# A change to a kernel

A Trainium2 kernel in raw Bass. Each change is traced through the code before it is run; then its result is given, and at the end why.

## The inputs

The reference program's inputs, by name, type and shape:

~~~text
L0_attn_x: float32 [1, 2048, 128]
L0_attn_w: float32 [128]
L0_attn_u: float32 [128]
L0_attn_rk: float32 [128]
L0_attn_rv: float32 [128]
L0_attn_rr: float32 [128]
L0_attn_crk: float32 [128]
L0_attn_crr: float32 [128]
L0_attn_Wk: float32 [128, 128]
L0_attn_Wv: float32 [128, 128]
L0_attn_Wr: float32 [128, 128]
L0_attn_Wck: float32 [512, 128]
L0_attn_Wcv: float32 [128, 512]
L0_attn_Wcr: float32 [128, 128]
L0_attn_ln1_g: float32 [128]
L0_attn_ln1_b: float32 [128]
L0_attn_ln2_g: float32 [128]
L0_attn_ln2_b: float32 [128]
L0_ffn_Wqkv: float32 [6, 128, 3072]
L0_ffn_q_scale: float32 [6, 64]
L0_ffn_k_scale: float32 [6, 64]
L0_ffn_Wo: float32 [6, 1024, 128]
L0_ffn_ln_g: float32 [6, 128]
L0_ffn_ln_b: float32 [6, 128]
L0_ffn_W1: float32 [6, 128, 682]
L0_ffn_b1: float32 [6, 682]
L0_ffn_W2: float32 [6, 341, 128]
L0_ffn_b2: float32 [6, 128]
L1_attn_Wk: float32 [32, 128]
L1_attn_Wv: float32 [32, 128]
L1_attn_Wq: float32 [32, 128]
L1_attn_Wo: float32 [128, 32]
L1_attn_ckw: float32 [32, 4]
L1_attn_ckb: float32 [32]
L1_attn_cvw: float32 [32, 4]
L1_attn_cvb: float32 [32]
L1_attn_cqw: float32 [32, 4]
L1_attn_cqb: float32 [32]
L1_attn_mW1: float32 [32, 32]
L1_attn_mW2: float32 [32, 32]
L1_attn_aW: float32 [32, 128]
L1_attn_ab: float32 [32]
L1_attn_eW: float32 [32, 128]
L1_attn_eb: float32 [32]
L1_attn_tW: float32 [32, 128]
L1_attn_tb: float32 [32]
L1_attn_norm_g: float32 [128]
L1_attn_gW: float32 [128, 128]
L1_attn_gb: float32 [128]
L1_ffn_W1: float32 [128, 512]
L1_ffn_b1: float32 [512]
L1_ffn_A1: float32 [3, 128, 8]
L1_ffn_B1: float32 [3, 8, 512]
L1_ffn_R1: float32 [128, 3]
L1_ffn_W2: float32 [512, 128]
L1_ffn_b2: float32 [128]
L1_ffn_A2: float32 [3, 512, 8]
L1_ffn_B2: float32 [3, 8, 128]
L1_ffn_R2: float32 [512, 3]
L2_attn_w_qkv: float32 [128, 3072]
L2_attn_w_out: float32 [1024, 128]
L2_attn_b_out: float32 [128]
L2_ffn_fast_b: float32 [16, 16]
L2_ffn_w_fc: float32 [512, 128]
L2_ffn_w_proj: float32 [128, 512]
L2_ffn_u: float32 [512, 16]
L2_ffn_v: float32 [16, 128]
L2_ffn_gate: float32 []
L3_attn_qkv_w: float32 [384, 128]
L3_attn_qkv_b: float32 [384]
L3_attn_out_w: float32 [128, 128]
L3_attn_out_b: float32 [128]
L3_attn_decay_alpha: float32 [16]
L3_ffn_W1: float32 [512, 128]
L3_ffn_b1: float32 [512]
L3_ffn_W2: float32 [128, 512]
L3_ffn_b2: float32 [128]
~~~

## The kernel

This version passes the check below. Parts that the changes do not touch are left out, as marked.

~~~python
from contextlib import ExitStack
import numpy as np
import concourse.bass as bass
from concourse import mybir
ALU = mybir.AluOpType
ACT = mybir.ActivationFunctionType
AX = mybir.AxisListType
F32 = mybir.dt.float32
BF16 = mybir.dt.bfloat16
P = 128
T = 2048
CH = 512
NCH = T // CH
NB = T // P
# ... lines 15 to 18 left out
class Steps:
    def __init__(self, eng, sem):
        self.eng, self.sem, self.n = eng, sem, 0
    def __call__(self, ins):
        self.n += 1
        ins.then_inc(self.sem, 1)
        self.eng.wait_ge(self.sem, self.n)
# ... lines 26 to 39 left out
def program(nc, d, out, stages=(0, 1, 2, 3), branches="af"):
    with ExitStack() as ctx:
# ... lines 42 to 46 left out
        def S(name):
            if "_in" in name and name not in whole:
                whole[name] = ctx.enter_context(nc.semaphore(name))
            if name in whole:
                return whole[name]
            mine = named.setdefault(scope["branch"], {})
            if name not in mine:
                mine[name] = SHARED[len(mine)]
            return mine[name]
        def sb(name, shape, dt=F32):
            return ctx.enter_context(nc.sbuf_tensor(name, shape, dt))
        PS = ctx.enter_context(nc.psum_tensor("banks", [P, 8, CH], F32))
        xT = sb("xT", [P, T])
        xn = sb("xn", [P, T])
# ... lines 61 to 65 left out
        def v(name):
            return vec[:, VI[name]:VI[name] + 1]
        def ck(buf, c, n=CH):
            return buf[:, c * n:(c + 1) * n]
# ... lines 70 to 81 left out
        def store_act(act):
            for c in range(NCH):
                act.wait_ge(S("y_turned"), c + 1)
                nc.scalar.activation(xtok[:, 4 * c:4 * c + 4].rearrange("p a b -> p (a b)"), PS[:, c], ACT.Copy).then_inc(S("y_ready"), 1)
# ... lines 86 to 110 left out
        def ln_dve(n, src, xc, std, dst, bank=0, it=0, g=None, b=None):
            dve = nc.vector
            for c in range(NCH):
                dve.wait_ge(S(n + "_mean"), it * NCH + (c + 1))
                nc.vector.tensor_tensor(ck(xc, c), ck(src, c), PS[:, bank + c], ALU.subtract).then_inc(S(n + "_xc"), 1)
            for c in range(NCH):
                dve.wait_ge(S(n + "_rstd"), it * NCH + (c + 1))
                if g is None:
                    nc.vector.tensor_tensor(ck(dst, c), ck(xc, c), ck(std, c), ALU.mult).then_inc(S(n + "_out"), 1)
                else:
                    nc.vector.tensor_tensor(ck(xc, c), ck(xc, c), ck(std, c), ALU.mult).then_inc(S(n + "_xhat"), 1)
                    dve.wait_ge(S(n + "_xhat"), it * NCH + (c + 1))
                    nc.vector.tensor_scalar(ck(dst, c), ck(xc, c), g, b, ALU.mult, ALU.add).then_inc(S(n + "_out"), 1)
        def branch_end(eng, k):
            eng.drain().then_inc(S("branch_end"), 1)
            eng.wait_ge(S("branch_end"), 5 * k)
            if eng is nc.gpsimd:
                eng.sem_clear(range(SHARED[0].num, SHARED[-1].num + 1)).then_inc(S("cleared"), 1)
            eng.wait_ge(S("cleared"), k)
            eng.drain()
# ... lines 131 to 213 left out
        def lf_loads_sp(sp):
            first = bass.ds(0, 1)
# ... lines 216 to 298 left out
        def rw_pe(pe):
# ... lines 300 to 304 left out
            def centre0(c):
                pe.wait_ge(S("rw_made"), 1)
                pe.wait_ge(S("xT_ready"), c + 1)
                nc.tensor.matmul(PS[:, 4 + c], rw_iavg, ck(xT, c), start=True, stop=True).then_inc(S("ln0_xc"), 1)
# ... lines 309 to 440 left out
        def rw_act(act):
            def tables(name):
                nc.scalar.preload_act_table_set(name)
            def load(c):
                act.wait_ge(S("x_turned"), c + 1)
                nc.scalar.activation(ck(xT, c), PS[:, c], ACT.Copy).then_inc(S("xT_ready"), 1)
# ... lines 447 to 595 left out
        def rw_dve(dve):
            st = Steps(dve, S("rw_step"))
            def xhat1(c):
                dve.wait_ge(S("ln0_rstd"), c + 1)
                nc.vector.tensor_tensor(ck(xn, c), PS[:, 4 + c], ck(z_std, c), ALU.mult).then_inc(S("ln0_out"), 1)
                dve.wait_ge(S("rw_rstd1"), c + 1)
                dve.wait_ge(S("ln0_out"), c + 1)
                nc.vector.tensor_tensor(sh(rw_cur, c), ck(xn, c), ck(z_sq, c), ALU.mult).then_inc(S("rw_xh1"), 1)
# ... lines 604 to 617 left out
            def gap(c):
                if c >= 2:
                    dve.wait_ge(S("rw_share"), c - 1)
                nc.vector.tensor_tensor(rw_gap[:, c % 2], ck(rw_M, c), PS[:, BK], ALU.subtract).then_inc(S("rw_gap"), 1)
            def newer(c):
                nc.vector.tensor_tensor(rw_e2[:, c % 2], PS[:, BK], sh(rw_M, c), ALU.subtract).then_inc(S("rw_newer"), 1)
            def older(c):
                nc.vector.tensor_tensor(rw_e1[:, c % 2], ck(rw_M, c), sh(rw_M, c), ALU.subtract).then_inc(S("rw_older"), 1)
# ... lines 626 to 654 left out
            def x1(c):
                nc.vector.tensor_tensor(ck(rw_x1, c), rw_y[:, c % 2], ck(xn, c), ALU.add).then_inc(S("rw_x1"), 1)
# ... lines 657 to 681 left out
            def done(c):
                dve.wait_ge(S("rw_rv"), c + 1)
                nc.vector.tensor_tensor(ck(xT, c), ck(xT, c), rw_out[:, c % 2], ALU.add).then_inc(S("x_attn0"), 1)
# ... lines 685 to 690 left out
            nc.vector.tensor_tensor(rw_iavg, ident, avg, ALU.subtract).then_inc(S("rw_made"), 1)
# ... lines 692 to 694 left out
            nc.vector.tensor_tensor(rw_wr[:, 1], ck(rw_w, 2, P), rw_wr[:, 0], ALU.subtract).then_inc(S("rw_made"), 1)
# ... lines 696 to 803 left out
        def lf_pe(pe):
# ... lines 805 to 849 left out
            def scores(n, l, end, half):
                if half == 0:
# ... lines 852 to 859 left out
                    pe.sem_inc(S("lf_masking"), 1)
# ... lines 861 to 962 left out
        def lf_act(act):
            def block_in(n, l):
# ... lines 965 to 969 left out
                nc.scalar.activation(lf_xb[0:DH, n % 4], lf_y[0:DH, 1 + t * P:1 + (t + 1) * P], ACT.Copy).then_inc(S("lf_xb"), 1)
                nc.scalar.activation(lf_xb[DH:P, n % 4], lf_y[DH:P, t * P:(t + 1) * P], ACT.Copy).then_inc(S("lf_xb"), 1)
# ... lines 972 to 986 left out
            def keep_q(n, l):
                if n >= 2:
                    act.wait_ge(S("lf_s"), l * NB + (n - 1))
                for j in range(2):
                    act.wait_ge(S("lf_tq"), l * 2 * NB + (2 * n + j + 1))
                    nc.scalar.activation(lf_qT[n % 2][:, 4 * j:4 * j + 4].rearrange("p a b -> p (a b)"), PS[:, 6 + j], ACT.Copy, scale=8.0).then_inc(S("lf_qT"), 1)
            def keep_k(n, l):
# ... lines 994 to 996 left out
                nc.scalar.activation(lf_kT[(n + 1) % 2][:, :, 0:WIN], k[:, :, P - WIN:P], ACT.Copy, scale=lf_one[:, 0:1]).then_inc(S("lf_kT"), 1)
            def keep_v(n, l):
# ... lines 999 to 1005 left out
                nc.scalar.activation(lf_V[n % 4], PS[:, 6:8].rearrange("p a b -> p (a b)"), ACT.Copy).then_inc(S("lf_v"), 1)
# ... lines 1007 to 1010 left out
            def keep_o(n, l):
# ... lines 1012 to 1014 left out
                nc.scalar.activation(lf_OT[n % 2].rearrange("p a (w q) -> p w a q", q=2 * WIN), PS[:, 0:2].rearrange("p w (a q) -> p w a q", q=2 * WIN),
                                     ACT.Copy).then_inc(S("lf_ot"), 1)
            def shifted(c, l):
# ... lines 1018 to 1021 left out
                nc.scalar.activation(lf_xc[0:DH], ck(lf_y2[:, 1:T + 1], f)[0:DH], ACT.Copy).then_inc(S("lf_xs"), 1)
                nc.scalar.activation(lf_xc[DH:P], ck(lf_y2, f)[DH:P], ACT.Copy).then_inc(S("lf_xs"), 1)
# ... lines 1024 to 1080 left out
        def lf_dve(dve):
            st = Steps(dve, S("lf_step"))
            st(nc.vector.memset(lf_y[:, 0:1], 0.0))
            for c in range(NCH):
                nc.vector.tensor_copy(ck(lf_y[:, 1:T + 1], c), ck(xn, c)).then_inc(S("lf_y"), 1)
# ... lines 1086 to 1118 left out
            def soft(n, l):
# ... lines 1120 to 1123 left out
                nc.vector.tensor_tensor(lf_E, s, lf_st[:, 0].unsqueeze(2).broadcast_to([P, HEADS, 2 * WIN]), ALU.subtract).then_inc(S("lf_sub"), 1)
# ... lines 1125 to 1142 left out
            def centre(c, l):
                dve.wait_ge(S("lf_mean"), l * NCH + (c + 1))
                nc.vector.tensor_tensor(lf_xc, lf_xc, PS[:, 6], ALU.subtract).then_inc(S("lf_xc"), 1)
# ... lines 1146 to 1193 left out
            for c in range(NCH):
                dve.wait_ge(S("lf_y"), DEPTH * NCH + c + 1)
                nc.vector.tensor_tensor(ck(xT, c), ck(xT, c), ck(lf_y[:, 1:T + 1], c), ALU.add).then_inc(S("x_ffn0"), 1)
# ... lines 1197 to 1282 left out
        def tf_pe(L):
            def f(pe):
# ... lines 1285 to 1292 left out
                for c in range(NCH):
                    for m in range(HT):
# ... lines 1295 to 1297 left out
                        nc.tensor.matmul(PS[:, m], tf_inT[:, m], ck(xn, c), start=True, stop=True).then_inc(S(n + "hmm"), 1)
# ... lines 1299 to 1307 left out
        def tf_fast_act(act):
            act.wait_ge(S("tf2_fv"), 1)
            nc.scalar.activation(tf_fv[0:16], PS[0:16, 0, 0:P], ACT.Copy).then_inc(S("tf2_fv_kept"), 1)
            act.wait_ge(S("tf2_uv"), 1)
            nc.scalar.activation(tf_uv.rearrange("p a b -> p (a b)"), PS[:, 1], ACT.Copy, scale=tf_gate).then_inc(S("tf2_uv_kept"), 1)
        def tf_turned_act(act, L):
            for j, t in enumerate((tf_inT, tf_outT)):
                act.wait_ge(S(f"tf{L}_turned"), j + 1)
                nc.scalar.activation(t.rearrange("p a b -> p (a b)"), PS[:, 2 + j], ACT.Copy).then_inc(S(f"tf{L}_wT"), 1)
# ... lines 1317 to 1331 left out
        def tf_early_dve(dve, L):
# ... lines 1333 to 1361 left out
            nc.vector.scalar_tensor_tensor(out=tf_tern[:, 1], in0=tf_out, scalar=tf_half[:, HT:HT + 1], in1=tf_abs[:, 1], op0=ALU.is_gt, op1=ALU.subtract).then_inc(S(n + "tern"), 1)
        def tf_dve(L, aside=None):
            def f(dve):
                n = f"tf{L}_"
                def add(c):
                    dve.wait_ge(S(n + "o"), c + 1)
                    a, op = (tf_scale[:, HT:HT + 1], ALU.mult) if L == 2 else (v("l3b2"), ALU.add)
                    nc.vector.scalar_tensor_tensor(out=ck(xT, c), in0=PS[:, 4 + c % 2], scalar=a, in1=ck(xT, c), op0=op, op1=ALU.add).then_inc(S(n + "x"), 1)
# ... lines 1370 to 1455 left out
        def at_pe(pe):
# ... lines 1457 to 1468 left out
            def turn(l, i):
# ... lines 1470 to 1474 left out
                for h in range(2):
                    if b == 0:
                        pe.wait_ge(S("at_exp"), l * 64 + (2 * (2 * c + x) + h + 1))
                        pe.sem_inc(S("at_turning"), 1)
                    elif h == 0:
                        pe.sem_inc(S("at_turning"), 1)
# ... lines 1481 to 1583 left out
        def at_act(act):
# ... lines 1585 to 1591 left out
            def turned(l, i):
# ... lines 1593 to 1596 left out
                nc.scalar.activation(at_PT[x][:, :, 4 * b:4 * b + n, t % 2 * P + at_D:(t % 2 + 1) * P],
                                     PS[:, 5, 0:n * P].rearrange("p (h a b) -> p h a b", h=2, b=at_D), ACT.Copy).then_inc(S("at_ptB"), 1)
            def inverse(l, q):
# ... lines 1600 to 1602 left out
                nc.scalar.activation(at_R, PS[:, 7], ACT.Copy).then_inc(S("at_rk"), 1)
            def made(l, c, i):
                take(at_made(c, i), l * 24 + (12 * (c // 8 + 1) + at_made(c, i) + 1), (c // 8 + 1) % 2)
            def take(u, n, p, bank=7):
# ... lines 1607 to 1610 left out
                if j == 0:
                    nc.scalar.activation(ck(at_q[p], g), PS[:, bank], ACT.Copy, scale=at_w[:, 3 * P:3 * P + 1]).then_inc(S("at_q"), 1)
                else:
                    nc.scalar.activation(at_V[p][:, 4 * g:4 * g + 4].rearrange("p a b -> p (a b)"), PS[:, bank], ACT.Copy).then_inc(S("at_v"), 1)
# ... lines 1615 to 1716 left out
        def at_pool(pool):
            def widen(l, q):
# ... lines 1719 to 1721 left out
                pool.sem_inc(S("at_widening"), 1)
# ... lines 1723 to 1730 left out
        MD, MC = 32, 64
# ... lines 1732 to 1785 left out
        s0, rest, end = slice(0, 1), slice(1, MC), slice(MC - 1, MC)
# ... lines 1787 to 1812 left out
        def tt_pe(pe):
            def projected(c):
                pe.wait_ge(S("ln1_out"), c + 1)
                nc.tensor.matmul(PS[:, c], tt_w[:, 0:P], ck(xn, c), start=True, stop=True).then_inc(S("tt_kvq"), 1)
                nc.tensor.matmul(PS[0:96, 4 + c], tt_w[:, P:P + 96], ck(xn, c), start=True, stop=True).then_inc(S("tt_gates"), 1)
# ... lines 1818 to 1822 left out
            def tokens(c, bank, first, last):
# ... lines 1824 to 1831 left out
                m.then_inc(S("tt_turned"), last - first)
# ... lines 1833 to 1837 left out
            def key_query(c, bank, first, last):
# ... lines 1839 to 1843 left out
                m.then_inc(S("tt_kq"), last - first)
# ... lines 1845 to 1853 left out
            def gates(c):
                pe.wait_ge(S("tt_oln"), c + 1)
                nc.tensor.matmul(PS[:, c], tt_gw, ck(xn, c), start=True, stop=True).then_inc(S("tt_og"), 1)
# ... lines 1857 to 2033 left out
        def tt_act(act):
            gb = tt_cw[0:96, 5:6]
            def inputs(c):
                act.wait_ge(S("tt_kvq"), c + 1)
                nc.scalar.activation(ck(tt_xp[:, 3:T + 3], c), PS[:, c], ACT.Copy).then_inc(S("tt_xp"), 1)
# ... lines 2039 to 2052 left out
            def keep_a(c, bank):
                nc.scalar.activation(part(tt_X, top, c)[:, :, s0], of_bank(top, bank)[:, :, s0], ACT.Identity, scale=-1.0, bias=1.0)
                nc.scalar.activation(part(tt_a, tok, c)[:, :, rest], of_bank(tok, bank)[:, :, rest], ACT.Identity, scale=-1.0, bias=1.0)
                nc.scalar.activation(part(tt_a, key, c)[:, :, rest], of_bank(tok, bank)[:, :, rest], ACT.Identity, scale=-1.0, bias=1.0).then_inc(S("tt_aa"), 1)
            def queries(c):
                act.wait_ge(S("tt_conv"), c + 1)
                nc.scalar.activation(ck(tt_q0, c)[lo], ck(tt_c, c)[hi], ACT.Copy).then_inc(S("tt_q0"), 1)
            def keep_tokens(c, bank):
# ... lines 2061 to 2065 left out
                nc.scalar.activation(tt_vt[tok, of(c)], z[:, :, 0:32], ACT.Copy).then_inc(S("tt_vt"), 1)
            def rows_ab(c):
                act.wait_ge(S("tt_scan"), 2 * c + 2)
                nc.scalar.activation(tt_RR[key, of(c)], part(tt_Y, tok, c), ACT.Copy).then_inc(S("tt_rows"), 1)
            def experts_turned(c):
                act.wait_ge(S("mo_tz"), c + 1)
                o = slice(64 * (c % 2), 64 * (c % 2) + 32)
                nc.scalar.activation(mo_zT0[o, c // 2], PS[o, 4 + c // 2], ACT.Copy).then_inc(S("mo_zT"), 1)
# ... lines 2074 to 2119 left out
            def keep(c):
# ... lines 2121 to 2123 left out
                nc.scalar.activation(mo_zp[:, c % 2], PS[:, c % 2], ACT.Copy).then_inc(S("mo_zp"), 1)
# ... lines 2125 to 2127 left out
            def turned(c):
# ... lines 2129 to 2132 left out
                nc.scalar.activation(mo_zT[o], PS[o, 1], ACT.Copy).then_inc(S("mo_zT"), 1)
            def outs(c):
                act.wait_ge(S("tt_o"), c + 1)
                nc.scalar.activation(ck(tt_osq, c), PS[:, c], ACT.Square).then_inc(S("tt_osq"), 1)
                nc.scalar.activation(ck(tt_o, c), PS[:, c], ACT.Copy, scale=v("norm_g")).then_inc(S("tt_okept"), 1)
# ... lines 2138 to 2142 left out
            def grad(n, p, ret):
# ... lines 2144 to 2149 left out
                nc.scalar.activation(tt_dpf[lo], PS[lo, 1, 0:MC], ACT.Copy).then_inc(S("tt_dpf"), 1)
# ... lines 2151 to 2160 left out
                nc.scalar.activation(tt_T[1 - p][key, 32:96], PS[key, 2, 0:64], ACT.Copy).then_inc(S("tt_w2"), 1)
            def ret(n, p, j):
# ... lines 2163 to 2165 left out
                else:
                    act.wait_ge(S("tt_rout"), n + 1)
                    nc.scalar.activation(one(tt_ret, lo, n), PS[lo, 3, 128:192], ACT.Copy).then_inc(S("tt_ret"), 1)
# ... lines 2169 to 2194 left out
        def tt_dve(dve):
# ... lines 2196 to 2199 left out
            def logits(z, g, st_, k):
# ... lines 2201 to 2203 left out
                nc.vector.tensor_tensor(g, z[:, :, ER:EZ], st_[:, 0].unsqueeze(2).broadcast_to([P, st_.shape[2], EX]), ALU.subtract).then_inc(S("mo_sub"), 1)
# ... lines 2205 to 2227 left out
            def added(c, bank):
                dve.wait_ge(S("mo_out"), c + 1)
                nc.vector.scalar_tensor_tensor(out=ck(xT, c), in0=PS[:, bank], scalar=v("l1b2"), in1=ck(xT, c), op0=ALU.add, op1=ALU.add).then_inc(S("x_ffn1"), 1)
# ... lines 2231 to 2238 left out
            def scaled(c):
# ... lines 2240 to 2242 left out
                nc.vector.tensor_tensor(ck(xT, c), ck(xT, c), ck(tt_o, c), ALU.add).then_inc(S("x_attn1"), 1)
# ... lines 2244 to 2341 left out
            def grad(n, p, ret):
# ... lines 2343 to 2352 left out
                nc.vector.scalar_tensor_tensor(out=tt_A[tok], in0=tt_tanh[tok], scalar=1.0, in1=z[tok, 64:96], op0=ALU.subtract, op1=ALU.mult).then_inc(S("tt_A"), 1)
                dve.wait_ge(S("tt_A"), n + 1)
                nc.vector.tensor_tensor(tt_B[tok], tt_tanh[tok], tt_A[tok], ALU.subtract).then_inc(S("tt_B"), 1)
                dve.wait_ge(S("tt_pt"), n + 1)
                nc.vector.tensor_tensor(z[tok, 32:64], PS[tok, 1, 0:32], tt_vt[tok, n], ALU.subtract).then_inc(S("tt_dpt"), 1)
# ... lines 2358 to 2426 left out
        bi_H, bi_D, bi_G = 16, 8, NCH
        bi_R = bi_H // 2 * bi_G
        bi_QP, bi_KP = (0, 0, 0, 1, 1, 2), (0, 1, 2, 0, 1, 0)
        bi_v = [arena.f32(2 * NB * 32).rearrange("p (h t f) -> p h t f", h=2, t=NB) for _ in range(2)]
        bi_PT = [arena.f32(2 * CH) for _ in range(4)]
        bi_part = [arena.bf16(T) for _ in range(6)]
        bi_va = arena.f32(bi_H * NB * 32).rearrange("p (h t f) -> p h t f", h=bi_H, t=NB)
# ... lines 2434 to 2446 left out
        bi_q, bi_kl, bi_kr = ([bi_feat[:, (2 * x + p) * T // 2:(2 * x + p + 1) * T // 2].bitcast(BF16) for p in range(2)] for x in range(3))
        bi_wqk = arena.f32(2 * P)
        bi_bqk = arena.f32(2)
        bi_wv = arena.f32(bi_H * 32)
        bi_woT = arena.f32(P)
        bi_bv = arena.f32(1)
        bi_bo = arena.f32(1)
        bi_wo = [arena.f32(P) for _ in range(2)]
# ... lines 2455 to 2466 left out
        bi_q32, bi_k32 = z_xc, z_sq
        bi_own = slice(32, 38)
        bi_seq = [(x, n) for n in range(16) for x in ("SL" if n != 13 else "SLM")]
        bi_LEAD = 5
        def bi_rounds(eng, first, rnd, last):
            first()
            rnd(0, 0, 0, 2, False)
            with eng.Fori(0, bi_R // 8 - 1) as i:
# ... lines 2475 to 2478 left out
            last(bi_R)
# ... lines 2480 to 2495 left out
        bi_fq = nc.dram_tensor("features_q", (54, bi_H, T), BF16, kind="Internal").ap()
        bi_fk = nc.dram_tensor("features_k", (48, bi_H, T), BF16, kind="Internal").ap()
        bi_fj = nc.dram_tensor("features_j", (2, 3, 2 * bi_H, T), BF16, kind="Internal").ap()
        def bi_feature(sp, dst, src):
            sp.dma_start(dst, src).then_inc(S("bi_feat_in"), 16)
        def bi_early_sp(sp):
            for n, t in (("alpha", bi_alpha), ("row", bi_row), ("off", bi_offs), ("tri", bi_tri), ("wqk", bi_wqk), ("bqk", bi_bqk), ("wv", bi_wv), ("woT", bi_woT), ("bv", bi_bv)):
                sp.dma_start(t, d["at3_" + n]).then_inc(S("bi_const_in"), 16)
            for m in range(3):
                sp.wait_ge(S("bi_jparts"), m + 1)
                t = bi_part[6 + m]
                for s in range(2):
                    bi_feature(sp, bi_fj[s, m], t[32 * s:32 * s + 32])
                    bi_feature(sp, bi_fq[32 + 3 * s + m], t[64 + 16 * s:80 + 16 * s])
                if m == 0:
                    sp.wait_ge(S("bi_zeroed"), 1)
                    for p in range(2):
                        for o in (0, 64):
                            bi_feature(sp, bi_q[p][o + 54:o + 60], t[96:102])
                            bi_feature(sp, bi_kl[p][o + 32:o + 38], t[102:108])
                            bi_feature(sp, bi_kr[p][o + 32:o + 38], t[108:114])
        def bi_load_q(eng, k, p, x):
            h, o = bass.ds(k * 2 + x, 1), 64 * x
            eng.dma_start(bi_q[p][o:o + 54], bi_fq[:, h].rearrange("r o t -> (r o) t")).then_inc(S(f"bi_head_in{p}"), 16)
        def bi_load_k(eng, k, p, x):
            h, o = bass.ds(k * 2 + x, 1), 64 * x
            for s, t in enumerate((bi_kl[p], bi_kr[p])):
                for to, part in ((slice(o, o + 32), bi_fk[0:32, h]), (slice(o + 38, o + 54), bi_fk[32:48, h])):
                    eng.dma_start(t[to], part.rearrange("r o t -> (r o) t")).then_inc(S(f"bi_head_in{p}"), 16)
        def bi_load_j(eng, k, p, x):
            h, o = bass.ds(k * 2 + x, 1), 64 * x
            for s, t in enumerate((bi_kl[p], bi_kr[p])):
                eng.dma_start(t[o + 54:o + 60], bi_fj[s].rearrange("m (r h) t -> (m r) h t", r=2)[:, h].rearrange("r o t -> (r o) t")).then_inc(S(f"bi_head_in{p}"), 16)
        def bi_load_v(eng, k, p):
# ... lines 2530 to 2563 stand in the diff
                for x in range(2):
                    bi_load_q(sp, k, p, x)
                    bi_load_k(sp, k, p, x)
                    bi_load_j(sp, k, p, x)
                bi_load_v(sp, k, p)
                bi_load_wo(sp, k, p)
            bi_load_q(sp, 1, 1, 0)
            bi_load_k(sp, 1, 1, 0)
            bi_load_q(sp, 1, 1, 1)
            bi_load_k(sp, 1, 1, 1)
            with sp.Fori(1, bi_H // 4) as i:
                for p in range(2):
                    sp.wait_ge(S("bi_pj"), i * 8 + (4 * p - 4))
                    load(i * 2 + p, p)
            sp.wait_ge(S("bi_head_in1"), bi_H // 4 * 256)
# ... lines 2579 to 2599 stand in the diff
                p, G = bi_at(j)
                t, c = divmod(u, 4)
                o = (4 * G + t) * P
                n = CH if c < G else 0 if c > G else (t + 1) * P
                if n:
                    for h in range(2):
                        m = nc.tensor.matmul(PS[:, 2 * slot + h, 0:n], bi_q[p][rows(h), o:o + P], bi_kl[p][rows(h), c * CH:c * CH + n], start=True, stop=c < G)
# ... lines 2607 to 2610 left out
                if n < CH:
                    for h in range(2):
                        m = nc.tensor.matmul(PS[:, 2 * slot + h, n:CH], bi_q[p][rows(h), o:o + P], bi_kr[p][rows(h), c * CH + n:(c + 1) * CH], start=True, stop=True)
                m.then_inc(S("bi_lg"), 1)
            def scores(j, k, slot):
# ... lines 2616 to 2618 left out
                if n < CH:
                    for h in range(2):
                        m = nc.tensor.matmul(PS[:, 2 * slot + h, n:CH], bi_kl[p][rows(h), k * P:(k + 1) * P], bi_q[p][rows(h), o + n:o + CH], start=True, stop=k // 4 < G)
# ... lines 2622 to 2625 left out
                if n:
                    for h in range(2):
                        m = nc.tensor.matmul(PS[:, 2 * slot + h, 0:n], bi_kr[p][rows(h), k * P:(k + 1) * P], bi_q[p][rows(h), o:o + n], start=True, stop=True)
# ... lines 2629 to 2636 left out
            def values(r, j, k, x):
# ... lines 2638 to 2640 left out
                for h in range(2):
                    for y in range(2):
                        c = 2 * h + y
                        m = nc.tensor.matmul(PS[32 * c:32 * c + 32, 6, 256 * x:256 * x + 256], bi_v[p][:, h, k + y], bi_PT[(k + y) % 4][:, h * CH + 256 * x:h * CH + 256 * x + 256],
# ... lines 2645 to 2657 left out
            def project(r, j):
                p, G = bi_at(j)
                pe.wait_ge(S("bi_on"), 1 + r + 1)
                nc.tensor.matmul(PS[:, 7], bi_wo[p], bi_on, start=True, stop=True).then_inc(S("bi_pj"), 1)
# ... lines 2662 to 2671 left out
            def rnd(r, j, pair, ahead, dn):
                for n in range(16):
# ... lines 2674 to 2689 left out
                        pe.wait_ge(S("bi_rk"), r + 0)
                        project(r - 1, j - 1)
                    if not ahead and n == 15:
                        pe.wait_ge(S("bi_ex"), r * 16 + 13)
                        tf_mean_pe(pe)
                    x = bi_ahead(r, j, ahead, n)
# ... lines 2696 to 2702 stand in the diff
                    if n == 13 and ahead:
# ... lines 2704 to 2721 stand in the diff
                    values(r - 1, r - 1, 14, x)
                pe.wait_ge(S("bi_x"), r)
                sums(r - 1)
                inverse(r - 1)
                tf_turn_pe(pe, 3)
                pe.wait_ge(S("bi_rk"), r)
                project(r - 1, r - 1)
            bi_rounds(pe, first, rnd, last)
        def bi_early_act(act):
            act.wait_ge(S("bi_const_in"), 16 * 9)
            nc.scalar.activation(bi_tmp[:, 0], bi_alpha, ACT.Abs).then_inc(S("bi_sp1"), 1)
            act.wait_ge(S("bi_sp1"), 1)
            nc.scalar.activation(bi_tmp[:, 0], bi_tmp[:, 0], ACT.Exp, scale=-1.0).then_inc(S("bi_sp2"), 1)
            act.wait_ge(S("bi_sp2"), 1)
            nc.scalar.activation(bi_tmp[:, 1], bi_tmp[:, 0], ACT.Ln, bias=1.0).then_inc(S("bi_sp3"), 1)
            nc.scalar.activation(bi_idb, ident, ACT.Copy).then_inc(S("bi_idb"), 1)
# ... lines 2738 to 2751 stand in the diff
                for h in range(2):
                    o = slice(64 * h + bi_own.start, 64 * h + bi_own.stop)
                    nc.scalar.activation(ck(bi_q[p], G)[o], PS[o, 2 * bi_slot("M", 13)], ACT.Copy).then_inc(S("bi_fr"), 1)
            def out_(r):
                act.wait_ge(S("bi_pv"), r * 8 + 8)
                act.wait_ge(S("bi_on"), 1 + r + 0)
                nc.scalar.activation(bi_ob, PS[:, 6], ACT.Copy).then_inc(S("bi_ok"), 1)
            def inverse(r):
                act.wait_ge(S("bi_iv"), r + 1)
                nc.scalar.activation(bi_rb, PS[:, 7], ACT.Copy).then_inc(S("bi_rk"), 1)
            def projected(r):
                act.wait_ge(S("bi_pj"), r + 1)
                act.wait_ge(S("bi_xa"), 1 + r + 0)
                nc.scalar.activation(bi_pb, PS[:, 7], ACT.Copy).then_inc(S("bi_x"), 1)
# ... lines 2766 to 2783 left out
            def first():
                act.sem_inc(S("bi_x"), 1)
                shift(0, 0)
            def last(r):
# ... lines 2788 to 2791 left out
            bi_rounds(act, first, rnd, last)
        def bi_early_dve(dve):
# ... lines 2794 to 2797 left out
            st(nc.vector.memset(bi_alpha[96:P, bi_H:bi_H + 1], 1.0))
            a2 = bi_alpha[:, 0:bi_H].rearrange("p (a b) -> p a b", b=2)
            st(nc.vector.tensor_copy(bi_slope[:, :, 6:8], a2))
            for x in range(3):
                st(nc.vector.tensor_copy(bi_cut, bi_alpha[:, 0:bi_H]))
                st(nc.vector.tensor_copy(bi_slope[:, :, 2 * x:2 * x + 2], bi_cut.rearrange("p (a b) -> p a b", b=2)))
                st(nc.vector.tensor_tensor(a2, a2, bi_slope[:, :, 2 * x:2 * x + 2], ALU.subtract))
            for h in range(2):
                r = slice(64 * h, 64 * h + 64)
                st(nc.vector.tensor_copy(bi_slope[r, :, 8:11], bi_slope[r, :, 0:6].rearrange("p a (x h) -> p a x h", h=2)[:, :, :, h]))
            nc.vector.tensor_scalar(bi_row, bi_row, bi_alpha[:, bi_H:bi_H + 1], None, ALU.mult).then_inc(S("bi_row"), 1)
        def bi_dve(dve):
            st = Steps(dve, S("bi_step"))
            def slopes(k, p):
                nc.vector.tensor_copy(bi_a[p].unsqueeze(1), bi_slope[:, k]).then_inc(S("bi_sa"), 1)
            def distances(n, p):
# ... lines 2814 to 2841 stand in the diff
                nc.vector.tensor_reduce(bi_max[j % 2][:, t, :, c], PS[:, 2 * slot:2 * slot + 2], AX.X, ALU.max).then_inc(S("bi_mx"), 1)
            def top(r, j):
                dve.wait_ge(S("bi_mx"), r * 16 + 16)
                if not isinstance(r, int) or r >= 1:
                    dve.wait_ge(S("bi_less"), r + 0)
                nc.vector.tensor_reduce(bi_mx8, bi_max[j % 2].rearrange("p t h c -> p (t h) c"), AX.X, ALU.max).then_inc(S("bi_top"), 1)
            def reciprocals(r):
# ... lines 2849 to 2851 left out
                nc.vector.tensor_reduce(bi_sum, PS[:, 7].rearrange("p (b h g f) -> p b h g f", b=4, h=2, g=2)[:, :, :, :, bi_D], AX.X, ALU.add).then_inc(S("bi_ss"), 1)
# ... lines 2853 to 2864 left out
                    if ahead and n == 15 - bi_LEAD:
                        top(r + 1, j + 1)
                    if dn and n == 5:
                        reciprocals(r - 1)
            def first():
# ... lines 2870 to 2877 stand in the diff
            bi_rounds(dve, first, rnd, last)
        def bi_early_pool(pool):
            nc.gpsimd.memset(bi_zero, 0.0).then_inc(S("bi_blank"), 1)
            nc.gpsimd.memset(bi_s3, 0.0).then_inc(S("bi_blank"), 1)
            nc.gpsimd.memset(bi_feat, 0.0).then_inc(S("bi_zeroed"), 1)
            pool.wait_ge(S("bi_row"), 1)
            for p in range(3):
                part = bi_part[6 + p]
                nc.gpsimd.tensor_copy(part, bi_row).then_inc(S("bi_jparts"), 1)
                pool.wait_ge(S("bi_jparts"), p + 1)
                if p < 2:
                    nc.gpsimd.tensor_tensor(bi_row, bi_row, part, ALU.subtract).then_inc(S("bi_jrest"), 1)
                    pool.wait_ge(S("bi_jrest"), p + 1)
        def bi_pool(pool):
# ... lines 2892 to 2896 left out
            def widen(r):
# ... lines 2898 to 2900 left out
                pool.sem_inc(S("bi_widening"), 1)
# ... lines 2902 to 2907 left out
            def add(r, j):
                p, G = bi_at(j)
                pool.wait_ge(S("bi_x"), 1 + r + 1)
                nc.gpsimd.tensor_tensor(ck(xT, G), ck(xT, G), bi_pb, ALU.add).then_inc(S("bi_xa"), 1)
            def split(r, j):
# ... lines 2913 to 2923 left out
                nc.gpsimd.tensor_tensor(s4, bi_si[p][:, G % 2].rearrange("p (s a) -> p s a", s=2), bi_mx8.rearrange("p t h -> p (t h)").unsqueeze(1).broadcast_to([P, 2, 8]),
                                        ALU.subtract).then_inc(S("bi_less"), 1)
                pool.wait_ge(S("bi_less"), r + 1)
                step(nc.gpsimd.tensor_tensor(to(0), s4, zero, ALU.add), 1)
                step(nc.gpsimd.tensor_tensor(s4, s4, to(0), ALU.subtract), 2)
                step(nc.gpsimd.tensor_tensor(to(1), s4, zero, ALU.add), 3)
                step(nc.gpsimd.tensor_tensor(s4, s4, to(1), ALU.subtract), 4)
                step(nc.gpsimd.tensor_tensor(to(2), s4, zero, ALU.add), 5)
                pool.sem_inc(S("bi_split"), 1)
# ... lines 2933 to 2941 left out
                if ahead:
                    split(r + 1, j + 1)
                if dn:
                    add(r - 1, j - 1)
            def first():
# ... lines 2947 to 2952 stand in the diff
            def last(r):
                widen(r - 1)
                pool.wait_ge(S("bi_xa"), r)
                normalise(r - 1)
                add(r - 1, r - 1)
            bi_rounds(pool, first, rnd, last)
        block = ctx.enter_context(nc.Block())
        def none(eng):
            pass
        def after(first, second):
            def both(eng):
                first(eng)
                second(eng)
# ... lines 2966 to 2970 left out
        def branches_of(eng, which, norm):
            k = 0
            for L in stages:
                for b in branches:
# ... lines 2975 to 2977 left out
                    if L and b == branches[0]:
                        norm(L)
                        if eng is nc.vector or eng is nc.gpsimd and L > 1:
                            eng.wait_ge(S(f"ln{L}_out"), NCH)
                    PARTS[L, b][which](eng)
                    k += 1
                    branch_end(eng, k)
# ... lines 2985 to 2990 left out
        def _(pe):
            branches_of(pe, 1, lambda L: ln_pe(f"ln{L}", xT, z_sq, bank=4))
# ... lines 2993 to 2998 left out
        def _(dve):
            branches_of(dve, 3, lambda L: ln_dve(f"ln{L}", xT, z_xc, z_std, xn, bank=4))
# ... lines 3001 to 3003 left out
def layout(**i):
    f = {k: np.asarray(a) for k, a in i.items()}
    rows = {"l1b2": "L1_ffn_b2", "l2bout": "L2_attn_b_out", "l3outb": "L3_attn_out_b", "l3b2": "L3_ffn_b2",
# ... lines 3007 to 3125 left out
~~~

## The check

Each version is built for the chip and then run in the instruction-level simulator with its race detector on. The run must end, and the outputs must be finite and agree with the reference within bounds. A version can fail by a data race, a semaphore race, a deadlock, NaN or inf, wrong values, a read of memory that it has not written, or a refusal by the build. The simulator fills memory that was never written with NaN and refuses most reads of bytes that still belong to an earlier tile.

## Change 1, to the kernel above

~~~diff
--- before.py
+++ after.py
@@ -2530,34 +2530,50 @@
             eng.dma_start(bi_v[p], bi_va[:, bass.ds(k * 2, 2)]).then_inc(S(f"bi_head_in{p}"), 16)
         def bi_load_wo(eng, k, p):
             eng.dma_start(bi_wo[p], d["at3_wo"][bass.ds(k, 1)].rearrange("o p f -> (o p) f")).then_inc(S(f"bi_head_in{p}"), 16)
+        def bi_row_of(j):
+            return 8 * j + (6 if j >= 4 else 0)
+        def bi_k_first(eng, t, m):
+            for j in range(6):
+                if bi_KP[j] == m:
+                    for x in range(2):
+                        o = 64 * x + bi_row_of(j)
+                        eng.dma_start(t[o:o + bi_D], bi_part[3 + m][bi_D * x:bi_D * x + bi_D]).then_inc(S("bi_first_in"), 16)
         def bi_sp(sp):
             sp.wait_ge(S("bi_feat_in"), 16 * 24)
-            for p in range(2):
-                bi_load_wo(sp, p, p)
-                for x in range(2):
-                    bi_load_j(sp, p, p, x)
-            first, rest = slice(0, 2), slice(2, bi_H)
-            def q_part(j, h, sem):
-                sp.wait_ge(S("bi_parts"), bi_QP[j] + 1)
-                o = 8 * j + (6 if j >= 4 else 0)
-                sp.dma_start(bi_fq[o:o + bi_D, h].rearrange("e h t -> h e t"), bi_part[bi_QP[j]][bi_D * h.start:bi_D * h.stop]).then_inc(S(sem), 16)
-            def k_part(j, h, sem):
-                sp.wait_ge(S("bi_parts"), bi_KP[j] + 4)
-                sp.dma_start(bi_fk[8 * j:8 * j + bi_D, h].rearrange("e h t -> h e t"), bi_part[3 + bi_KP[j]][bi_D * h.start:bi_D * h.stop]).then_inc(S(sem), 16)
+            sp.dma_start(bi_wo[0], d["at3_wo"][0]).then_inc(S("bi_first_in"), 16)
+            for x in range(2):
+                for s, t in enumerate((bi_kl[0], bi_kr[0])):
+                    sp.dma_start(t[64 * x + 54:64 * x + 60], bi_fj[s].rearrange("m (r h) t -> (m r) h t", r=2)[:, x]).then_inc(S("bi_first_in"), 16)
+                sp.dma_start(bi_q[0][64 * x + bi_own.start:64 * x + bi_own.stop], bi_fq[bi_own, x]).then_inc(S("bi_first_in"), 16)
+            bi_load_wo(sp, 1, 1)
+            for x in range(2):
+                bi_load_j(sp, 1, 1, x)
+            def q_first(m, t, sem):
+                for j in range(6):
+                    if bi_QP[j] == m:
+                        for x in range(2):
+                            o = 64 * x + bi_row_of(j)
+                            sp.dma_start(bi_q[0][o:o + bi_D, t], bi_part[m][bi_D * x:bi_D * x + bi_D, t]).then_inc(S(sem), 16)
+            for m in range(3):
+                sp.wait_ge(S("bi_qp0"), m + 1)
+                q_first(m, slice(0, CH), "bi_first_in")
+            for m in range(3):
+                sp.wait_ge(S("bi_kp"), m + 1)
+                bi_k_first(sp, bi_kl[0], m)
+            sp.wait_ge(S("bi_qp"), 3)
+            for m in range(3):
+                q_first(m, slice(CH, 2 * CH), "bi_second_in")
+            rest = slice(2, bi_H)
             for j in range(6):
-                q_part(j, first, "bi_feat_in")
-            for j in (0, 3, 5, 1, 4, 2):
-                k_part(j, first, "bi_feat_in")
-            sp.wait_ge(S("bi_feat_in"), 16 * 36)
-            sp.sem_inc(S("bi_written"), 1)
-            bi_load_q(sp, 0, 0, 0)
-            bi_load_k(sp, 0, 0, 0)
-            sp.wait_ge(S("bi_va"), NB)
+                sp.dma_start(bi_fk[8 * j:8 * j + bi_D, rest].rearrange("e h t -> h e t"), bi_part[3 + bi_KP[j]][2 * bi_D:P]).then_inc(S("bi_rest_in"), 16)
+            sp.wait_ge(S("bi_qp"), 9)
+            for m in range(3):
+                q_first(m, slice(2 * CH, T), "bi_others_in")
             sp.wait_ge(S("bi_ones"), 1)
-            bi_load_v(sp, 0, 0)
+            sp.dma_start(bi_v[0], bi_va[:, 0:2]).then_inc(S("bi_values_in"), 16)
             for j in range(6):
-                q_part(j, rest, "bi_rest_in")
-                k_part(j, rest, "bi_rest_in")
+                o = bi_row_of(j)
+                sp.dma_start(bi_fq[o:o + bi_D, rest].rearrange("e h t -> h e t"), bi_part[bi_QP[j]][2 * bi_D:P]).then_inc(S("bi_rest_in"), 16)
             bi_load_v(sp, 1, 1)
             sp.wait_ge(S("bi_rest_in"), 16 * 12)
             def load(k, p):
@@ -2579,21 +2595,18 @@
             tf_early_sp(3)(sp)
         def bi_pe(pe):
             pe.wait_ge(S("bi_const_in"), 16 * 9)
-            for x in range(2):
-                for c in range(NCH):
-                    if x == 0:
-                        pe.wait_ge(S("ln3_out"), c + 1)
-                    nc.tensor.matmul(PS[:, 4 * x + c], ck(bi_wqk, x, P), ck(xn, c), start=True, stop=True).then_inc(S("bi_qk"), 1)
-            for t in range(NB):
-                if t < 4:
-                    pe.wait_ge(S("bi_q32"), t + 1)
+            for c in range(NCH):
+                pe.wait_ge(S("ln3_out"), c + 1)
+                nc.tensor.matmul(PS[:, 4 + c], ck(bi_wqk, 1, P), ck(xn, c), start=True, stop=True).then_inc(S("bi_kmm"), 1)
+                nc.tensor.matmul(PS[:, c], ck(bi_wqk, 0, P), ck(xn, c), start=True, stop=True).then_inc(S("bi_qmm"), 1)
+            def token_values(t):
+                if t < 2:
+                    pe.wait_ge(S("bi_k32"), t + 3)
                 else:
-                    pe.wait_ge(S("bi_va"), t - 3)
-                nc.tensor.matmul(PS[:, t % 4], ck(xn, t, P), bi_wv, start=True, stop=True).then_inc(S("bi_vmm"), 1)
-            pe.wait_ge(S("bi_k32"), NCH)
-            nc.tensor.matmul(PS[:, 7, 0:1], bi_woT, bi_bv, start=True, stop=True).then_inc(S("bi_bvo"), 1)
-            pe.wait_ge(S("bi_bo"), 1)
-            pe.wait_ge(S("bi_va"), NB)
+                    pe.wait_ge(S("bi_va"), t - 1)
+                nc.tensor.matmul(PS[:, 6 + t % 2], ck(xn, t, P), bi_wv, start=True, stop=True).then_inc(S("bi_vmm"), 1)
+            for t in range(12):
+                token_values(t)
             def rows(h):
                 return slice(64 * h, 64 * h + 64)
             def logits(j, u, slot):
@@ -2696,7 +2709,7 @@
                     if x:
                         if x[2] == 0 and x[1] % 4 == 0:
                             q, f = x[1] // 4, pair + (j + 2) // 8
-                            pe.wait_ge(S(f"bi_head_in{q}"), f * 256 + 256)
+                            pe.wait_ge(S(f"bi_head_in{q}"), f * 256 + 256 * q)
                             pe.wait_ge(S("bi_ai"), f * 2 + (q + 1))
                         free(r, "L", n, ahead, dn)
                         logits(x[1], x[2], bi_slot("L", n))
@@ -2704,18 +2717,27 @@
                         free(r, "M", n, ahead, dn)
                         shift(r + 1, bi_slot("M", n))
             def first():
-                pe.wait_ge(S("bi_head_in0"), 256)
+                pe.wait_ge(S("bi_first_in"), 16 * 43)
                 pe.wait_ge(S("bi_ai"), 1)
+                pe.wait_ge(S("bi_q32"), NCH)
                 for u in range(16):
                     if u >= 3:
                         pe.wait_ge(S("bi_mx"), u - 2)
                     logits(0, u, u % 3)
+                    if u in (4, 7, 10, 13):
+                        token_values(12 + (u - 4) // 3)
+                pe.wait_ge(S("bi_va"), NB)
+                nc.tensor.matmul(PS[:, 7, 0:1], bi_woT, bi_bv, start=True, stop=True).then_inc(S("bi_bvo"), 1)
                 pe.wait_ge(S("bi_mx"), 16)
                 shift(0, bi_slot("M", 13))
+                pe.wait_ge(S("bi_second_in"), 16 * 12)
                 for u in range(bi_LEAD):
                     if u >= 2:
                         pe.wait_ge(S("bi_mx"), 16 + u - 1)
                     logits(1, u, 2 * (u % 2))
+                pe.wait_ge(S("bi_others_in"), 16 * 12)
+                pe.wait_ge(S("bi_values_in"), 16)
+                pe.wait_ge(S("bi_bo"), 1)
             def last(r):
                 values(r - 1, r - 1, 12, 1)
                 for x in range(2):
@@ -2738,14 +2760,18 @@
             nc.scalar.activation(bi_trib, bi_tri[:, 0:4 * P], ACT.Copy).then_inc(S("bi_idb"), 1)
         def bi_act(act):
             for c in range(NCH):
-                act.wait_ge(S("bi_qk"), 4 + c + 1)
+                act.wait_ge(S("bi_kmm"), c + 1)
                 nc.scalar.activation(ck(bi_k32, c), PS[:, 4 + c], ACT.Identity, bias=bi_bqk[:, 1:2]).then_inc(S("bi_k32"), 1)
-            for t in range(NB):
-                act.wait_ge(S("bi_vmm"), t + 1)
-                nc.scalar.activation(bi_va[:, :, t], PS[:, t % 4].rearrange("p (h f) -> p h f", f=32), ACT.Copy).then_inc(S("bi_va"), 1)
-            act.wait_ge(S("bi_written"), 1)
-            bi_load_q(act, 0, 0, 1)
-            bi_load_k(act, 0, 0, 1)
+            def keep_values(first, last):
+                for t in range(first, last):
+                    act.wait_ge(S("bi_vmm"), t + 1)
+                    nc.scalar.activation(bi_va[:, :, t], PS[:, 6 + t % 2].rearrange("p (h f) -> p h f", f=32), ACT.Copy).then_inc(S("bi_va"), 1)
+            keep_values(0, 3)
+            for m in range(3):
+                act.wait_ge(S("bi_kp"), m + 1)
+                bi_k_first(act, bi_kr[0], m)
+                keep_values(3 * m + 3, 3 * m + 6)
+            keep_values(12, NB)
             def shift(r, j):
                 p, G = bi_at(j)
                 act.wait_ge(S("bi_sh"), r + 1)
@@ -2814,28 +2840,24 @@
                 dve.wait_ge(S("bi_sa"), n + 1)
                 nc.vector.tensor_tensor(bi_si[p].rearrange("p a (s h) -> p (a s) h", h=2), bi_offs.rearrange("p (a h) -> p a h", h=2),
                                         bi_a[p][:, 6:8].unsqueeze(1).broadcast_to([P, 16, 2]), ALU.mult).then_inc(S("bi_sd"), 1)
+            def cut(parts, f, done):
+                for p, dst in enumerate(parts):
+                    nc.vector.tensor_copy(dst, f).then_inc(S(done), 1)
+                    dve.wait_ge(S(done), p + 1)
+                    if p < 2:
+                        st(nc.vector.tensor_tensor(f, f, dst, ALU.subtract))
+            def scaled_q(c):
+                dve.wait_ge(S("bi_qmm"), c + 1)
+                nc.vector.tensor_scalar(ck(bi_q32, c), PS[:, c], bi_bqk[:, 0:1], bi_D ** -0.5, ALU.add, ALU.mult).then_inc(S("bi_q32"), 1)
+                dve.wait_ge(S("bi_q32"), c + 1)
+            scaled_q(0)
+            cut([ck(t, 0) for t in bi_part[0:3]], ck(bi_q32, 0), "bi_qp0")
             slopes(bass.ds(0, 1), 0)
             distances(0, 0)
-            def cut(k, f):
-                for p in range(3):
-                    dst = bi_part[3 * k + p]
-                    nc.vector.tensor_copy(dst, f).then_inc(S("bi_parts"), 1)
-                    dve.wait_ge(S("bi_parts"), 3 * k + p + 1)
-                    if p < 2:
-                        st(nc.vector.tensor_tensor(f, f, dst, ALU.subtract))
-            for c in range(NCH):
-                dve.wait_ge(S("bi_qk"), c + 1)
-                nc.vector.tensor_scalar(ck(bi_q32, c), PS[:, c], bi_bqk[:, 0:1], bi_D ** -0.5, ALU.add, ALU.mult).then_inc(S("bi_q32"), 1)
-            dve.wait_ge(S("bi_q32"), NCH)
-            cut(0, bi_q32)
             dve.wait_ge(S("bi_k32"), NCH)
-            cut(1, bi_k32)
-            dve.wait_ge(S("bi_va"), NB)
-            nc.vector.memset(bi_va.rearrange("p h t f -> p (h t) f")[:, :, bi_D:bi_D + 1], 1.0).then_inc(S("bi_ones"), 1)
-            dve.wait_ge(S("bi_bvo"), 1)
-            nc.vector.tensor_tensor(bi_bo, PS[:, 7, 0:1], v("l3outb"), ALU.add).then_inc(S("bi_bo"), 1)
-            dve.wait_ge(S("bi_bo"), 1)
-            nc.vector.tensor_scalar(xT[:, :], xT[:, :], bi_bo, None, ALU.add).then_inc(S("bi_xb"), 1)
+            cut(bi_part[3:6], bi_k32, "bi_kp")
+            for c in range(1, NCH):
+                scaled_q(c)
             def maxima(n, j, u, slot):
                 t, c = divmod(u, 4)
                 dve.wait_ge(S("bi_lg"), n + 1)
@@ -2870,8 +2892,12 @@
                 for u in range(16):
                     maxima(u, 0, u, u % 3)
                 top(0, 0)
+                dve.wait_ge(S("bi_bvo"), 1)
+                nc.vector.tensor_tensor(bi_bo, PS[:, 7, 0:1], v("l3outb"), ALU.add).then_inc(S("bi_bo"), 1)
                 for u in range(bi_LEAD):
                     maxima(16 + u, 1, u, 2 * (u % 2))
+                dve.wait_ge(S("bi_bo"), 1)
+                nc.vector.tensor_scalar(xT[:, :], xT[:, :], bi_bo, None, ALU.add).then_inc(S("bi_xb"), 1)
             def last(r):
                 tf_early_dve(dve, 3)
                 reciprocals(r - 1)
@@ -2947,6 +2973,17 @@
                 pool.sem_inc(S("bi_on"), 1)
                 pool.sem_inc(S("bi_xa"), 1)
                 slopes(0, 0)
+                for c in range(1, NCH):
+                    q = ck(bi_q32, c)
+                    pool.wait_ge(S("bi_q32"), c + 1)
+                    for p in range(3):
+                        nc.gpsimd.tensor_copy(ck(bi_part[p], c), q).then_inc(S("bi_qp"), 1)
+                        pool.wait_ge(S("bi_qp"), 3 * c + p - 2)
+                        if p < 2:
+                            nc.gpsimd.tensor_tensor(q, q, ck(bi_part[p], c), ALU.subtract).then_inc(S("bi_qrest"), 1)
+                            pool.wait_ge(S("bi_qrest"), 2 * c + p - 1)
+                pool.wait_ge(S("bi_va"), NB)
+                nc.gpsimd.memset(bi_va.rearrange("p h t f -> p (h t) f")[:, :, bi_D:bi_D + 1], 1.0).then_inc(S("bi_ones"), 1)
                 pool.wait_ge(S("bi_sd"), 1)
                 split(0, 0)
                 pool.wait_ge(S("bi_xb"), 1)
~~~

### Trace

1. Hunks in order.
 - SP: the first head pair goes by SBUF-to-SBUF DMA from `bi_part` into `bi_q[0]`, `bi_kl[0]`; new `bi_first_in`, `bi_second_in`, `bi_others_in`, `bi_values_in`, `bi_qp0`, `bi_qp`, `bi_kp`; `bi_written`, `bi_parts` go.
 - PE start: `bi_kmm` into banks 4..7, `bi_qmm` into 0..3; value matmuls in banks 6 and 7, twelve of them here.
 - PE round: the `bi_head_in` threshold.
 - PE `first()`: new waits, four value matmuls, `bi_bvo` moved in.
 - ACT: `keep_values` interleaved with DMAs into `bi_kr[0]`.
 - DVE: `cut` over chunk 0 of q and all of k; `bi_bo` and `bi_xb` move to `first()`.
 - Pool: cuts q chunks 1..3 and writes the ones.

2. DMA counts. `bi_first_in`: wo 1; per x two j rows and one own row, so 6; `q_first` over three m gives 6*2 = 12; SP's `bi_k_first` 12; ACT's 12. The sum is 43, matching `16 * 43`. `bi_second_in` and `bi_others_in` get 12 each, `bi_values_in` 1. The Trainium skill's DMA page warns that an intermediate semaphore value does not say which bytes landed; each PE wait here is the full total. `bi_rest_in` is 6 + 6 = 12, as awaited.

3. Is the round threshold right? Pair 0 on slot 0 no longer uses `bi_head_in0`. Its first increments come from `load(2, 0)`: q 2, k 8, j 4, v 1, wo 1 = 16, so 256. The wait `f * 256 + 256 * q` at f=1, q=0 is 256. Slot 1, f=0, is 256: wo 1, j 4, v 1, q 2, k 8. At f=3, q=1 it is 1024, equal to SP's `bi_H // 4 * 256`. Closed.

4. Rows. `bi_row_of` gives 0, 8, 16, 24, then 38, 46. The former path put `bi_fq` rows 0:54 straight into `bi_q`, and `bi_fk` 0:32 and 32:48 into k rows 0:32 and 38:54. These agree. Rows 32:38 of q come from `bi_fq[bi_own, x]`, those of k from the early DMAs, and rows 54:60 of q too. SP waits for `bi_feat_in` 16*24 first; the early count is 12 + 12 = 24. `bi_part[m][bi_D * x:...]` is head x, as the former `bi_D * h.start` was. Rest `[2 * bi_D:P]` is 112 partitions for 14 heads of 8. Closed.

5. Projection banks. Can `bi_kmm` for chunk 0 overwrite bank 4 while the norm uses it? `ln_dve` reads `PS[:, bank + c]` for all chunks before any `_out`, and PE waits `ln3_out` c + 1, so the mean banks are free. The variance banks are in left-out lines. `bi_k32` overwrites `z_sq` chunk c after `bi_kmm` c + 1, behind the norm's output for that chunk.

6. Values. t=0 waits `bi_k32` 3 (bank 6 held chunk 2), t=1 waits 4 (bank 7), t=2 waits `bi_va` 1, t=11 waits 10, t=15 waits 14. Each is the previous reader of that bank. ACT keeps 0..2, then 3..5, 6..8, 9..11 behind `bi_kp` 1..3, then 12..15. At u = 4, 7, 10, 13, PE issues t = 12, 13, 14, 15. Logits hold banks 0..5 through `u % 3`; `bi_q32` 4 frees 0..3, and the earlier `bi_k32` wait covers 4 and 5. No bank conflict between the value reads and the logits.

7. Is there a cycle? PE's twelve values depend on ACT, which depends on `bi_kp` from DVE, which needs only `bi_qmm` 1 and `bi_k32` 4, both earlier. `bi_first_in` needs `bi_qp0` 3, `bi_kp` 3 and ACT's DMAs, all issued before ACT stops for value 12. Pool's `bi_va` 16 needs PE inside `first()` and DVE's `maxima`, neither waiting on Pool's ones. `bi_ai` is produced in left-out code; Pool's `slopes(0, 0)` stays ahead of the new loop. SP's `bi_qp` 3 and 9 come from that loop, and `bi_ones` follows `bi_va` 16. PE reaches `bi_values_in` after its own value matmuls. No cycle appears in the printed lines.

8. Pool loop. `bi_qp` waits are 3c+p-2: 1, 2, 3 at c=1, then 4..6, then 7..9. `bi_qrest` waits are 2c+p-1: 1, 2; 3, 4; 5, 6. Each step awaits the previous one. The operands are SBUF, fp32 and bf16, legal for GpSimd. `bi_q32` chunk c is handed over by its own count. The ones memset follows `bi_va` 16, so ACT's writes are finished, and SP's `bi_v[0]` load awaits `bi_ones`. Closed.

9. Chunk reads. `logits(0, u)` reads q columns 0:512 plus all of k; `logits(1, u)` reads 512:1024 behind `bi_second_in`. This takes `bi_at(j)` as G = j for j below 4, whose definition is left out; the guard `x[1] % 4 == 0` and `q = x[1] // 4` fit it. ACT's shift writes the own rows, disjoint from the later DMAs' rows. The rounds, which need the rest, start after `bi_others_in` and `bi_values_in`.

10. `bi_bvo` writes bank 7 after `bi_va` 16; DVE reads it after `top(0, 0)`. The following PE work uses banks 0, 1, 4, 5 and the shift bank; the lead's slots are 0 and 2, so slot 1 is the likely shift slot. PE waits `bi_bo` before the rounds reuse bank 7. DVE waits `bi_bo` before reading it as a scalar, and Pool's `bi_xb` wait still precedes its adds to `xT`.

11. ACT's DMA into `bi_kr[0]`: is it ordered behind Pool's `nc.gpsimd.memset(bi_feat, 0.0)`? The removed `bi_written` gave that through SP. Now ACT waits only `bi_kp`. If the early parts run in an earlier branch, `branch_end` with `5 * k` orders all five engines after Pool's memset. The table `PARTS` is left out. The use of `tf_early_dve(dve, 3)` inside this branch for the following one suggests such placement, but does not prove it. The early feature DMAs still in flight touch rows 32:38, not ACT's rows.

12. Semaphores: six shared names replace three, and four `_in` names are added; the pool's size is left out. Each new counter that is awaited at intermediate values has one incrementing engine; `bi_first_in` has two issuers but is awaited only at its total.

13. Weighing: no fault follows from the printed lines. The riskiest new access is ACT's DMA into `bi_kr[0]` without `bi_written`; `eng.wait_ge(S("branch_end"), 5 * k)` closes it if the early part belongs to the preceding branch. The semaphore supply is the second unseen point. The forecast is a pass.

Verdict before the run: it passes the check (chance of passing: 75 in 100).

### Result

The version passed the check.

## Why change 1 passed

A near version failed with a semaphore race:

~~~text
SemaphoreRace: PE (I-13587) waits for semaphore $238 bi_second_in >= 192, which can be met by SP (I-744) (incremented it to 16), SP (I-745) (incremented it to 32), SP (I-746) (incremented it to 48), SP (I-747) (incremented it to 64), SP (I-748) (incremented it to 80), SP (I-749) (incremented it to 96), SP (I-750) (incremented it to 112), SP (I-751) (incremented it to 128), SP (I-752) (incremented it to 144), SP (I-753) (incremented it to 160), SP (I-754) (incremented it to 176), SP (I-755) (incremented it to 192) and also by SP (I-763) (incremented it to 208), SP (I-764) (incremented it to 224), SP (I-765) (incremented it to 240), SP (I-766) (incremented it to 256), SP (I-767) (incremented i [cut]
~~~

From that version to this one:

~~~diff
--- before.py
+++ after.py
@@ -2569,5 +2569,5 @@
             sp.wait_ge(S("bi_qp"), 9)
             for m in range(3):
-                q_first(m, slice(2 * CH, T), "bi_second_in")
+                q_first(m, slice(2 * CH, T), "bi_others_in")
             sp.wait_ge(S("bi_ones"), 1)
             sp.dma_start(bi_v[0], bi_va[:, 0:2]).then_inc(S("bi_values_in"), 16)
@@ -2736,5 +2736,5 @@
                         pe.wait_ge(S("bi_mx"), 16 + u - 1)
                     logits(1, u, 2 * (u % 2))
-                pe.wait_ge(S("bi_second_in"), 16 * 24)
+                pe.wait_ge(S("bi_others_in"), 16 * 12)
                 pe.wait_ge(S("bi_values_in"), 16)
                 pe.wait_ge(S("bi_bo"), 1)
~~~

The easiest place to break was the loading of head pair 0's q rows in pieces. SP issues twelve DMAs for columns `slice(CH, 2 * CH)`, then twelve for `slice(2 * CH, T)`. Between them stand the `bi_fk` stores and `sp.wait_ge(S("bi_qp"), 9)`, and neither waits for the first twelve to land.

In the near version both sets incremented `bi_second_in`. PE's `>= 192` before `logits(1, u, ...)` is 12 * 16. The message says I-744 to I-755 can meet it, and also I-763 onward, which carry the count to 208 and beyond. By the Trainium skill's DMA page, sharing a queue does not order a later DMA's write behind an earlier DMA's write, and two in flight on one semaphore can fill each other's count. PE could then read columns 512 to 767 of `bi_q[0]` before they landed.

Here `q_first(m, slice(2 * CH, T), "bi_others_in")` gives the later set its own semaphore, so 192 on `bi_second_in` takes all twelve of the earlier set. PE awaits the later set with `pe.wait_ge(S("bi_others_in"), 16 * 12)`. `bi_first_in`, 43 DMAs from two issuers, is likewise awaited only at its total. The deciding rule is in both message and skill page.

On a chip. No chip run of this version is shown, and a pass in the simulator leaves that open.

The trace in hindsight. The forecast was right. Step 2 decided it: it counted 43, 12, 12 and 1 DMAs and noted that "each PE wait here is the full total", citing the DMA page's warning. Step 12 repeats it for `bi_first_in`.



The result settles, for the checker, the doubts that rested on left-out lines: the norm's variance banks in step 5, the producer of `bi_ai` in step 7, `bi_at` in step 9, the shift slot in step 10, the order of `bi_feat`'s memset before ACT's DMA in step 11, and the semaphore supply in step 12. Step 11 leaned on a guess about `PARTS`.

To carry over. When one load is split into pieces that are awaited separately, check that no later DMA can increment the semaphore behind an earlier wait before the increments which that wait counts have all arrived; give each piece its own semaphore or order the later issue behind the earlier completion.
